# A change to a kernel

A Trainium2 kernel in raw Bass. Each change is traced through the code before it is run; then its result is given, and at the end why.

## The kernel

This version passes the check below. Parts that the changes do not touch are left out, as marked.

~~~python
import concourse.bass as bass
from concourse import mybir
from contextlib import ExitStack, contextmanager
F32 = mybir.dt.float32
F16 = mybir.dt.float16
I32 = mybir.dt.int32
ALU = mybir.AluOpType
ACT = mybir.ActivationFunctionType
AX_X = mybir.AxisListType.X
P = 128
WEIGHT_SCALE = 64.0
ROUND = 1.5 * 2.0**23
EPS = 1e-05
@contextmanager
def stage_semaphores(nc, name):
    held = []
    def sem(n):
        held.append(nc.alloc_semaphore(name=f"{name}_{n}"))
        return held[-1]
    yield sem
# ... lines 21 to 34 left out
def free(engine, semaphore, value):
    if not (isinstance(value, int) and value <= 0):
        engine.wait_ge(semaphore, value)
def each(engine, n, body):
    body(0)
    with engine.Fori(1, n) as m:
        body(m)
def staggered(engine, count, *steps):
    ahead, behind = max(d for _, d in steps), -min(d for _, d in steps)
    def pair(m):
        for p in range(2):
            for step, distance in steps:
                j = p + distance
                if not isinstance(m, int) or 0 <= 2 * m + j < count:
                    step(m + j // 2, j % 2)
    start, end = 1 + (behind + 1) // 2, (count - ahead) // 2
    for m in range(-((ahead + 1) // 2), start):
        pair(m)
    with engine.Fori(start, end) as m:
        pair(m)
    for m in range(end, (count + behind + 1) // 2):
        pair(m)
def layernorm_scales(dve, order, x_all, stats, mean_var, var, rstd, rtmp, s_var, s_root):
    V = dve
    T = x_all.shape[1]
    for t in range(T):
        order.tick(V.bn_stats(stats[:, t, :], x_all[:, t, :]))
    order.wait()
    for t in range(T):
        order.tick(V.bn_aggr(mean_var[:, t, :], stats[:, t, :]))
    order.wait()
    V.tensor_scalar(var[:], mean_var[:, :, 1], EPS, None, ALU.add).then_inc(s_var, 1)
    dve.wait_ge(s_root, 1)
    order(V.reciprocal(rstd[:], rstd[:]))
    order(V.tensor_tensor(rtmp[:], rstd[:], rstd[:], ALU.mult))
    order(V.tensor_tensor(rtmp[:], rtmp[:], var[:], ALU.mult))
    order(V.tensor_scalar(rtmp[:], rtmp[:], -0.5, 1.5, ALU.mult, ALU.add))
    order(V.tensor_tensor(rstd[:], rstd[:], rtmp[:], ALU.mult))
def broadcast_rows(ap, rows, n):
    return bass.AP(tensor=ap.tensor, offset=ap.offset, ap=[[0, rows], [1, n]])
def experts(nc, name, x, gate_source, wg, bg, w1, b1, w2, b2, x_sum, normed, choices, capacity):
    tokens, D = x.shape
    E = wg.shape[1]
    F = w1.shape[2]
    T, DC, FC = tokens // P, D // P, F // P
# ... lines 80 to 86 stand in the diff
    CHUNK = 1024
    CPE = 2 * DC * F // CHUNK
    assert DC * F == FC * D and CPE == 4 and DC == 2 and FC == 8
    GC = 2
    with ExitStack() as ctx:
        sem = ctx.enter_context(stage_semaphores(nc, name))
        def sb(n, shape, dt):
            return ctx.enter_context(nc.sbuf_tensor(f"{name}_{n}", shape, dt))
        def pb(n, shape, dt):
            return ctx.enter_context(nc.psum_tensor(f"{name}_{n}", shape, dt))
        w_hi = sb("w_hi", [P, E, CPE, CHUNK], F16)
        w_lo = sb("w_lo", [P, E, CPE, CHUNK], F16)
        staged = [sb(f"staged{c}", [P, CHUNK], F32) for c in range(CPE)]
        x_all = sb("x_all", [P, T, D], F32)
        flat = x_all[:].rearrange("p t d -> p (t d)")
        h32 = flat[:, 0:FC * R]
        at = FC * R
        parts = flat[:, at:at + 2 * FC * R].bitcast(F16)
        h_hi, h_lo = ([parts[:, (2 * i + p) * FC * R:(2 * i + p + 1) * FC * R].rearrange("p (c t) -> p c t", c=FC)
                       for p in range(2)] for i in range(2))
# ... lines 107 to 115 stand in the diff
        b2_all = sb("b2_all", [P, E, D], F32)
        wg_sb = sb("wg_sb", [P, DC, E], F32)
        bg_sb = sb("bg_sb", [P, E], F32)
        ident = sb("ident", [P, P], F32)
        before = sb("before", [P, P], F16)
        ones = sb("ones", [P, P], F16)
        expert_no = sb("expert_no", [P, E], F32)
        lane_no = sb("lane_no", [P, P], F32)
        pad_row = sb("pad_row", [P, 1], F32)
        token_1 = sb("token_1", [P, T], F32)
        stats = sb("stats", [P, T, 6], F32)
        mean_var = sb("mean_var", [P, T, 2], F32)
        rstd = sb("rstd", [P, T], F32)
        rtmp = sb("rtmp", [P, T], F32)
        logits = sb("logits", [P, T, E], F32)
        work = sb("work", [P, T, E], F32)
        onehot = [sb(f"onehot{c}", [P, T, E], F32) for c in range(choices)]
        oh16 = sb("oh16", [P, T, E], F16)
        best = [sb(f"best{c}", [P, T], F32) for c in range(choices)]
        first = sb("first", [P, T], F32)
        weight = [sb(f"weight{c}", [P, T], F32) for c in range(choices)]
        total = sb("total", [P, E, T], F32)
        running = sb("running", [P, E, T], F32)
        one_t = sb("one_t", [P, T], F32)
        tiles_of = sb("tiles_of", [P, E], F32)
        start_of = sb("start_of", [P, E], F32)
        ends_of = sb("ends_of", [P, E], F32)
        slot_div = [sb(f"slot_div{c}", [P, T], F32) for c in range(choices)]
        slot_mod = [sb(f"slot_mod{c}", [P, T], F32) for c in range(choices)]
        pick_lane = [sb(f"pick_lane{p}", [P, P], F32) for p in range(2)]
        pick_tile = [sb(f"pick_tile{p}", [P, 2, NS], F32) for p in range(2)]
        row_f = sb("row_f", [P, NS], F32)
        pad_f = sb("pad_f", [P, NS], F32)
        row_of_slot = sb("row_of_slot", [P, NS], I32)
# ... lines 150 to 156 stand in the diff
        y_ps = [pb(f"y_ps{p}", [P, 512], F32) for p in range(2)]
        s_x = [sem(f"x_quarter{q}_loaded") for q in range(4)]; s_small = sem("small_loaded"); s_gate_in = [sem(f"gate_in{p}_loaded") for p in range(2)]
        s_staged = [sem(f"staged{c}_loaded") for c in range(CPE)]
        s_hi = sem("w_hi_done"); s_split = sem("w_split")
        s_const = sem("constants"); s_pool = sem("pool_order"); s_dve = sem("dve_order"); s_act = sem("act_order")
        s_var = sem("variances"); s_root = sem("roots"); s_normed = sem("normed"); s_stored = sem("normed_stored"); s_begun = sem("x_sum_begun")
        s_go = sem("pool_goes_on")
        s_b1 = sem("b1_transposed"); s_b1T = sem("b1T_ready")
        s_tr = [sem(f"gate_transposed{p}") for p in range(2)]; s_trc = [sem(f"gateT{p}_ready") for p in range(2)]
        s_lg = [sem(f"logits_from{p}") for p in range(2)]
        s_diff = sem("exp_in"); s_exp = sem("exp_out")
        s_oh = sem("onehots"); s_count = sem("counts")
# ... lines 169 to 182 stand in the diff
            x_tiles = x.rearrange("(t p) d -> p t d", p=P)
            for q in range(4):
                n = T // 4
                sp.dma_start(x_all[:, q * n:(q + 1) * n, :], x_tiles[:, q * n:(q + 1) * n, :]).then_inc(s_x[q], 16)
            sp.dma_start(wg_sb[:], wg.rearrange("(c p) e -> p c e", p=P)).then_inc(s_small, 16)
            if bg is not None:
                sp.dma_start(bg_sb[:], broadcast_rows(bg, P, E)).then_inc(s_small, 16)
            sp.dma_start(b1_rows[:], b1.rearrange("e (c f) -> (e c) f", f=P)).then_inc(s_small, 16)
            sp.dma_start(b2_all[:].rearrange("p e d -> p (e d)"), broadcast_rows(b2, P, E * D)).then_inc(s_small, 16)
            def load_expert(e):
                w1_e = w1[e].rearrange("(c p) f -> p c f", p=P)
                w2_e = w2[e].rearrange("(c p) d -> p c d", p=P)
                for c in range(CPE):
                    if not (isinstance(e, int) and e == 0):
                        sp.wait_ge(s_split, (e - 1) * CPE + c + 1)
                    if c < 2:
                        sp.dma_start(staged[c][:], w1_e[:, c, :]).then_inc(s_staged[c], 16)
                    else:
                        sp.dma_start(staged[c][:].rearrange("p (c d) -> p c d", d=D),
                                     w2_e[:, (c - 2) * 4:(c - 1) * 4, :]).then_inc(s_staged[c], 16)
            if gate_source is not None:
                g_tiles = gate_source.rearrange("(t p) d -> p t d", p=P)
                for p in range(2):
                    sp.dma_start(gate_in[p][:], g_tiles[:, p * GC:(p + 1) * GC, :]).then_inc(s_gate_in[p], 16)
                load_expert(0)
                with sp.Fori(1, T // GC // 2) as m:
                    for p in range(2):
                        for k in range(GC):
                            sp.wait_ge(s_tr[k], 2 * m - 1 + p)
                        sp.dma_start(gate_in[p][:], g_tiles[:, bass.ds((2 * m + p) * GC, GC), :]).then_inc(s_gate_in[p], 16)
            else:
                load_expert(0)
            sp.wait_ge(s_normed, 1)
            n_tiles = normed[0:tokens].rearrange("(t p) d -> p t d", p=P)
            sp.dma_start(n_tiles, x_all[:]).then_inc(s_stored, 16)
            sp.dma_start(normed[tokens:tokens + P], x_all[:, 0, :]).then_inc(s_stored, 16)
            with sp.Fori(1, E) as e:
                load_expert(e)
            for k in range(2):
                sp.wait_ge(s_added[k], 16 * NT)
        @block.gpsimd
        def _(pool):
            order = Order(pool, s_pool)
            order(nc.gpsimd.memset(ident[:], 0.0))
            order(nc.gpsimd.memset(before[:], 1.0))
            nc.gpsimd.memset(ones[:], 1.0).then_inc(s_const, 1)
            nc.gpsimd.memset(one_t[:], 1.0).then_inc(s_const, 1)
            nc.gpsimd.affine_select(out=ident[:], in_=ident[:], compare_op=ALU.not_equal, fill=1.0, base=0,
                                    pattern=[[-1, P]], channel_multiplier=1).then_inc(s_const, 1)
            nc.gpsimd.affine_select(out=before[:], in_=before[:], compare_op=ALU.is_gt, fill=0.0, base=0,
                                    pattern=[[1, P]], channel_multiplier=-1).then_inc(s_const, 1)
            kw = dict(allow_small_or_imprecise_dtypes=True)
            nc.gpsimd.iota(expert_no[:], pattern=[[1, E]], base=0, channel_multiplier=0, **kw).then_inc(s_const, 1)
# ... lines 236 to 274 stand in the diff
            c, r = divmod(fc * D, CHUNK)
            return w[:, bass.ds(e, 1), 2 + c, r:r + D].rearrange("p a f -> p (a f)")
        @block.tensor
        def _(pe):
            pe.wait_ge(s_const, 8)
            pe.wait_ge(s_small, 48 + 16 * (bg is not None))
            nc.tensor.transpose(y_ps[0][:, 0:E * FC], b1_rows[:], ident[0:E * FC, 0:E * FC]).then_inc(s_b1, 1)
            lg = y_ps[1]
            if gate_source is None:
                pe.wait_ge(s_normed, 1)
            def gate_transpose(m, k, p):
                free(pe, s_trc[p], m * GC + k // 2)
                if gate_source is not None:
                    g = k // GC
                    if k % GC == 0:
                        pe.wait_ge(s_gate_in[g], 16 * (m + 1))
                    src = gate_in[g][:, k % GC, :]
                    for c in range(DC):
                        last = nc.tensor.transpose(xT_ps[p][:, c * P:(c + 1) * P], src[:, c * P:(c + 1) * P], ident[:])
                    last.then_inc(s_tr[p], 1)
                else:
                    for c in range(DC):
                        src = x_all[:, bass.ds(2 * GC * m + k, 1), c * P:(c + 1) * P].rearrange("p a d -> p (a d)") if not isinstance(m, int) else x_all[:, 2 * GC * m + k, c * P:(c + 1) * P]
                        last = nc.tensor.transpose(xT_ps[p][:, c * P:(c + 1) * P], src, ident[:])
                    last.then_inc(s_tr[p], 1)
            def gate_logits(m, k, p):
                pe.wait_ge(s_trc[p], m * GC + k // 2 + 1)
                t = 2 * GC * m + k
                for c in range(DC):
                    last = nc.tensor.matmul(lg[:, bass.ds(t * E, E)], gateT[p][:, c, :], wg_sb[:, c, :],
                                            start=(c == 0), stop=(c == DC - 1))
                last.then_inc(s_lg[p], 1)
            if gate_source is not None:
                def gate_tiles(m):
                    for k in range(2 * GC):
                        gate_transpose(m, k, k % 2)
                        if k % 2:
                            gate_logits(m, k - 1, 0)
                            gate_logits(m, k, 1)
                each(pe, T // GC // 2, gate_tiles)
            else:
                for m in range(T // GC // 2):
                    for k in range(2 * GC):
                        gate_transpose(m, k, k % 2)
                        if k % 2:
                            gate_logits(m, k - 1, 0)
                            gate_logits(m, k, 1)
            pe.wait_ge(s_oh, 1)
            pairs = oh16[:].rearrange("p t e -> p (t e)")
            nc.tensor.matmul(h_ps[:, 0, 0:T * E], before[:], pairs, start=True, stop=True)
            nc.tensor.matmul(h_ps[:, 1, 0:T * E], ones[:], pairs, start=True, stop=True).then_inc(s_count, 1)
            rounds = T * choices
            table = h_ps[:, 2, 0:2 * NS]
            def pick(m, p, start, stop):
                pe.wait_ge(s_pick[p], m + 1)
                nc.tensor.matmul(table, pick_lane[p][:], pick_tile[p][:].rearrange("p a n -> p (a n)"),
                                 start=start, stop=stop, skip_group_check=True).then_inc(s_picked[p], 1)
            pick(0, 0, True, False)
            pick(0, 1, False, False)
            with pe.Fori(1, rounds // 2 - 1) as m:
                for p in range(2):
# ... lines 336 to 343 stand in the diff
                    pe.wait_ge(s_xl[p], m)
# ... lines 345 to 351 stand in the diff
            def layer1(m, p, e, fc):
                b, q = divmod(fc, 2)
                if fc == 0:
                    pe.wait_ge(s_xl[p], m + 1)
                if q == 0:
                    free(pe, s_h32[1 - p], 4 * (m - 1 + p) + b + 1)
                out = h_ps[:, b, q * R:(q + 1) * R]
                for c in range(DC):
                    hi, lo = w1_at(w_hi, e, c, fc), w1_at(w_lo, e, c, fc)
                    nc.tensor.matmul(out, hi, xT_hi[p][:, c, :], start=(c == 0), stop=False)
                    nc.tensor.matmul(out, hi, xT_lo[p][:, c, :], start=False, stop=False)
                    last = nc.tensor.matmul(out, lo, xT_hi[p][:, c, :], start=False, stop=(c == DC - 1))
                if q == 1:
                    last.then_inc(s_h[p], 1)
            def layer2(m, p, e, fc):
                if fc % 2 == 0:
                    pe.wait_ge(s_hl[p], 4 * m + 1 + fc // 2)
                if fc == 0:
                    free(pe, s_yb[p], m)
                hi, lo = w2_at(w_hi, e, fc), w2_at(w_lo, e, fc)
                for k in range(2):
                    out = y_ps[p][:, k * D:(k + 1) * D]
                    rows = slice(k * P, (k + 1) * P)
                    nc.tensor.matmul(out, h_hi[p][:, fc, rows], hi, start=(fc == 0 and k == 0), stop=False, skip_group_check=True)
                    nc.tensor.matmul(out, h_hi[p][:, fc, rows], lo, start=False, stop=False, skip_group_check=True)
# ... lines 377 to 389 stand in the diff
                        layer1(m, p, e, fc)
                        if e_before is not None:
                            layer2(m - 1 + p, 1 - p, e_before, fc)
# ... lines 393 to 404 stand in the diff
            for c in range(CPE):
                act.wait_ge(s_staged[c], 16 * (e + 1))
                nc.scalar.activation(w_hi[:, e, c, :], staged[c][:], ACT.Copy, scale=WEIGHT_SCALE).then_inc(s_hi, 1)
        @block.scalar
        def _(act):
            if gate_source is not None:
                act.dma_start(x_sum[0:tokens], x).then_inc(s_begun, 16)
                act.dma_start(x_sum[tokens:tokens + P], x[0:P]).then_inc(s_begun, 16)
            act.wait_ge(s_var, 1)
            nc.scalar.activation(rstd[:], rtmp[:], ACT.Sqrt).then_inc(s_root, 1)
            act.wait_ge(s_b1, 1)
            nc.scalar.activation(b1T[:], y_ps[0][:, 0:E * FC], ACT.Copy).then_inc(s_b1T, 1)
            split_hi(act, 0)
            def gate_copy(n, p):
                act.wait_ge(s_tr[p], n + 1)
                if not (isinstance(n, int) and n == 0):
                    act.wait_ge(s_lg[p], n)
                nc.scalar.activation(gateT[p].rearrange("p c t -> p (c t)"), xT_ps[p][:, 0:D], ACT.Copy).then_inc(s_trc[p], 1)
            gate_copy(0, 0)
            gate_copy(0, 1)
            with act.Fori(1, T // 2) as n:
                for p in range(2):
                    gate_copy(n, p)
            act.wait_ge(s_diff, 1)
            if choices == 2:
                nc.scalar.activation(weight[1][:], rtmp[:], ACT.Exp).then_inc(s_exp, 1)
            else:
                nc.scalar.activation(work[:], work[:], ACT.Exp).then_inc(s_exp, 1)
            def x_high(m, p):
                act.wait_ge(s_xt[p], m + 1)
                free(act, s_h[p], 4 * m)
                nc.scalar.activation(xT_hi[p][:].rearrange("p c t -> p (c t)"), xT_ps[p][:], ACT.Copy).then_inc(s_xh[p], 1)
            def hidden(m, p, i):
                e = act.value_load(expert_of_tile[0:1, bass.ds(i, 1)], min_val=0, max_val=E - 1)
                for b in range(4):
                    act.wait_ge(s_h[p], 4 * m + b + 1)
                    free(act, s_hl[1 - p], 4 * (m - 1 + p) + b + 1)
                    for q in range(2):
                        fc = 2 * b + q
                        last = nc.scalar.activation(h32[:, fc * R:(fc + 1) * R], h_ps[:, b, q * R:(q + 1) * R],
                                                    ACT.Relu, bias=b1T[:, bass.ds(e * FC + fc, 1)], scale=1 / WEIGHT_SCALE)
# ... lines 446 to 458 stand in the diff
            x_high(M - 1, 1)
            hidden(M - 1, 0, NT - 2)
            hidden(M - 1, 1, NT - 1)
        def split_lo(dve, e):
            for c in range(CPE):
                dve.wait_ge(s_hi, e * CPE + c + 1)
                nc.vector.scalar_tensor_tensor(w_lo[:, e, c, :], staged[c][:], WEIGHT_SCALE, w_hi[:, e, c, :],
                                               ALU.mult, ALU.subtract).then_inc(s_split, 1)
        @block.vector
        def _(dve):
            V = nc.vector
            order = Order(dve, s_dve)
            for t in range(T):
                if t % (T // 4) == 0:
                    dve.wait_ge(s_x[t // (T // 4)], 16)
                order.tick(V.bn_stats(stats[:, t, :], x_all[:, t, :]))
            order.wait()
            for t in range(T):
                order.tick(V.bn_aggr(mean_var[:, t, :], stats[:, t, :]))
            order.wait()
            V.tensor_scalar(rtmp[:], mean_var[:, :, 1], EPS, None, ALU.add).then_inc(s_var, 1)
            dve.wait_ge(s_root, 1)
            order(V.reciprocal(rstd[:], rstd[:]))
            order(V.tensor_tensor(first[:], rstd[:], rstd[:], ALU.mult))
            order(V.tensor_tensor(first[:], first[:], rtmp[:], ALU.mult))
            order(V.tensor_scalar(first[:], first[:], -0.5, 1.5, ALU.mult, ALU.add))
            order(V.tensor_tensor(rstd[:], rstd[:], first[:], ALU.mult))
            for t in range(T):
                order.tick(V.tensor_scalar(x_all[:, t, :], x_all[:, t, :], mean_var[:, t, 0:1], rstd[:, t:t + 1],
                                           ALU.subtract, ALU.mult))
            order.wait()
            V.nop().then_inc(s_normed, 1)
            split_lo(dve, 0)
            def by_expert(ap):
                return ap.unsqueeze(2).to_broadcast([P, T, E])
# ... lines 494 to 558 left out
            order(V.tensor_scalar(expert_f[:], lane_no[:, 0:NT], start_of[:, 1:2], None, ALU.is_ge))
            for e in range(2, E):
                order(V.scalar_tensor_tensor(expert_f[:], lane_no[:, 0:NT], start_of[:, e:e + 1], expert_f[:],
                                             ALU.is_ge, ALU.add))
            order(V.tensor_copy(expert_of_tile[:], expert_f[:]))
            def picks(m, p, c, t):
                free(dve, s_picked[p], m)
# ... lines 566 to 570 left out
            if choices == 2:
                picks(0, 0, 0, 0)
                picks(0, 1, 1, 0)
                with dve.Fori(1, T) as t:
                    for c in range(2):
                        picks(t, c, c, t)
            else:
                picks(0, 0, 0, 0)
                picks(0, 1, 0, 1)
                with dve.Fori(1, T // 2) as m:
                    for p in range(2):
                        picks(m, p, 0, 2 * m + p)
            for p in range(2):
                dve.wait_ge(s_picked[p], T * choices // 2)
            table = h_ps[:, 2, 0:2 * NS]
            order(V.tensor_scalar(pad_f[:], table[:, 0:NS], 0.0, pad_row[:], ALU.is_equal, ALU.mult))
            order(V.scalar_tensor_tensor(row_f[:], table[:, 0:NS], -1.0, pad_f[:], ALU.add, ALU.add))
            order(V.tensor_copy(row_of_slot[:], row_f[:]))
            order(V.tensor_copy(weight_of_slot[:], table[:, NS:2 * NS]))
            V.nop().then_inc(s_table, 1)
            def x_low(m, p):
                dve.wait_ge(s_xh[p], m + 1)
                V.tensor_tensor(xT_lo[p][:].rearrange("p c t -> p (c t)"), xT_ps[p][:],
                                xT_hi[p][:].rearrange("p c t -> p (c t)"), ALU.subtract).then_inc(s_xl[p], 1)
            def hidden_split(m, p):
                for b in range(4):
                    dve.wait_ge(s_h32[p], 4 * m + b + 1)
                    if b == 0:
                        free(dve, s_l2[p], m)
                    part = h32[:, b * 2 * R:(b + 1) * 2 * R]
                    hi, lo = (h[p][:, 2 * b:2 * b + 2, :].rearrange("p c t -> p (c t)") for h in (h_hi, h_lo))
                    V.tensor_copy(hi, part).then_inc(s_hh[p], 1)
                    dve.wait_ge(s_hh[p], 4 * m + b + 1)
                    V.tensor_tensor(lo, part, hi, ALU.subtract).then_inc(s_hl[p], 1)
            def result(m, p, i):
                e = dve.value_load(expert_of_tile[0:1, bass.ds(i, 1)], min_val=0, max_val=E - 1)
                dve.wait_ge(s_l2[p], m + 1)
                free(dve, s_added[1], 16 * (2 * m + p - 1))
                V.scalar_tensor_tensor(y[p], y_ps[p][:].rearrange("p (k d) -> p k d", k=2), 1 / WEIGHT_SCALE,
                                       b2_all[:, bass.ds(e, 1), :].to_broadcast([P, 2, D]), ALU.mult, ALU.add).then_inc(s_yb[p], 1)
                dve.wait_ge(s_yb[p], m + 1)
                for k in range(2):
# ... lines 613 to 619 stand in the diff
                    x_low(m + p, 1 - p)
# ... lines 621 to 627 stand in the diff
                    result(m - 1 + p, 1 - p, 2 * m + p - 1)
            x_low(M - 1, 1)
            hidden_split(M - 1, 0)
            result(M - 2, 1, NT - 3)
            hidden_split(M - 1, 1)
            result(M - 1, 0, NT - 2)
            result(M - 1, 1, NT - 1)
def this(engine, semaphores, m, p):
    engine.wait_ge(semaphores[p], m + 1)
def last(engine, semaphores, m, p):
    free(engine, semaphores[1 - p], m + p)
def attention(nc, name, x_all, x_sum, context, mask, wq, bq, wk, bk, wv, bv, wo, bo):
    B = x_all.shape[1]
    D = x_all.shape[2]
    DC = D // P
    H = 16
    DK = D // H
    HC = H // 2
    V1 = DK + 1
    QS = WEIGHT_SCALE * float(DK) ** 0.5
    assert D == 2 * P and DK == 16
    with ExitStack() as ctx:
        sem = ctx.enter_context(stage_semaphores(nc, name))
        def sb(n, shape, dt):
            return ctx.enter_context(nc.sbuf_tensor(f"{name}_{n}", shape, dt))
        def pb(n, shape, dt):
            return ctx.enter_context(nc.psum_tensor(f"{name}_{n}", shape, dt))
        def two(n):
            return [sem(f"{n}_{p}") for p in range(2)]
        c_in = [sb(f"c_in{p}", [P, D], F32) for p in range(2)]
        w_rows = sb("w_rows", [P, 4, DC, D], F32)
        wT_hi = sb("wT_hi", [P, 4, DC, D], F16)
        wT_lo = sb("wT_lo", [P, 4, DC, D], F16)
        kvT_hi = sb("kvT_hi", [P, DC, 2 * D], F16)
        kvT_lo = sb("kvT_lo", [P, DC, 2 * D], F16)
        biases = sb("biases", [P, 4, D], F32)
        mask_sb = sb("mask_sb", [P, P], I32)
        masked = sb("masked", [P, P], I32)
        tiny = sb("tiny", [P, P], F32)
        ident = sb("ident", [P, P], F32)
# ... lines 668 to 690 left out
        S = pb("S", [P, 2, HC, P], F32)
# ... lines 692 to 694 left out
        s_x = sem("x_loaded"); s_c = two("context_loaded"); s_w = sem("weights_loaded")
        s_pool = sem("pool_order"); s_dve = sem("dve_order"); s_const = sem("constants")
        s_var = sem("variance"); s_root = sem("root"); s_prep = sem("dve_prepared")
# ... lines 698 to 711 left out
        s_go = sem("dve_goes_on")
        M = B // 2
        def slots(engine, slot):
            def run(group, i):
                def on(step, distance, *args):
                    j = i + distance
                    if isinstance(group, int) and not 0 <= 4 * group + j < B:
# ... lines 719 to 726 left out
            with engine.Fori(first, last_) as group:
# ... lines 728 to 733 left out
        def _(sp):
            sp.dma_start(x_all[:], x_sum.rearrange("(t p) d -> p t d", p=P)).then_inc(s_x, 16)
# ... lines 736 to 740 left out
            def load(m):
                for p in range(2):
                    free(sp, s_tp[p], m)
                    sp.dma_start(c_in[p][:], context[bass.ds((2 * m + p) * P, P), :]).then_inc(s_c[p], 16)
            each(sp, M, load)
        @block.gpsimd
        def _(pool):
            order = Order(pool, s_pool)
            order(nc.gpsimd.memset(ident[:], 0.0))
            order(nc.gpsimd.memset(ident16[:], 0.0))
            for i in (ident, ident16):
# ... lines 752 to 771 left out
            each(pool, M, pair)
        @block.tensor
        def _(pe):
            pe.wait_ge(s_const, 7)
            pe.wait_ge(s_w, 16 * 9)
            for i in range(4):
# ... lines 778 to 780 left out
                for r in range(DC):
                    for c in range(DC):
                        mm = nc.tensor.transpose(front[p][:, (c * DC + r) * P:(c * DC + r + 1) * P],
                                                 w_rows[:, i, r, c * P:(c + 1) * P], ident[:])
                mm.then_inc(s_wt[p], 1)
            pe.wait_ge(s_prep, 1)
            def front_in(m, p, i):
# ... lines 788 to 790 left out
                for c in range(DC):
                    nc.tensor.transpose(front[0][:, c * P:(c + 1) * P], xn[:, c * P:(c + 1) * P], ident[:])
                for c in range(DC):
                    mm = nc.tensor.transpose(front[0][:, (2 + c) * P:(3 + c) * P], c_in[p][:, c * P:(c + 1) * P], ident[:])
# ... lines 795 to 823 left out
            def scores(m, p, i, r):
# ... lines 825 to 828 left out
                rows = slice(64 * r, 64 * r + 64)
                for c in range(HC):
                    mm = nc.tensor.matmul(S[:, r, c, :], qT[p][rows, c, :], kT[p][rows, c, :], start=True, stop=True)
                mm.then_inc(s_s[r][p], 1)
            def prob_transposes(m, p, i, r):
                this(pe, s_exp[r], m, p)
                for c in range(HC):
                    mm = nc.tensor.transpose(S[:, r, c, :], prob[:, r * HC + c, :], ident[:])
# ... lines 837 to 847 left out
            def out_transposes(m, p, i):
                this(pe, s_o, m, p)
                last(pe, s_done, m, p)
                for c in range(DC):
                    mm = nc.tensor.transpose(oT_ps[:, c * P:(c + 1) * P], o32[:, c * P:(c + 1) * P], ident[:])
# ... lines 853 to 921 left out
        def _(dve):
# ... lines 923 to 959 left out
            def softmax_shift(m, p, i, r):
                this(dve, s_s[r], m, p)
                wide = [P, HC, P]
                dve.sem_inc(s_go)
# ... lines 964 to 1001 left out
            for p in range(2):
                dve.wait_ge(s_done[p], M)
def gated_ffn(nc, name, x_all, w_gate, w_up, w_down, up_raw, out):
    T, D = x_all.shape[1], x_all.shape[2]
    tokens = T * P
    I = w_gate.shape[0]
# ... lines 1008 to 1018 left out
    with ExitStack() as ctx:
        sem = ctx.enter_context(stage_semaphores(nc, name))
        def sb(n, shape, dt):
            return ctx.enter_context(nc.sbuf_tensor(f"{name}_{n}", shape, dt))
        def pb(n, shape, dt):
            return ctx.enter_context(nc.psum_tensor(f"{name}_{n}", shape, dt))
        def two(n):
            return [sem(f"{n}_{p}") for p in range(2)]
# ... lines 1027 to 1029 left out
        W = IC * D
        rows = [flat[:, T * D + i * W:T * D + (i + 1) * W] for i in range(3)]
# ... lines 1032 to 1038 left out
        ident = sb("ident", [P, P], F32)
# ... lines 1040 to 1062 left out
        s_w = [sem(f"rows{i}_loaded") for i in range(3)]
        s_const = sem("constants"); s_pool = sem("pool_order"); s_dve = sem("dve_order")
        s_var = sem("variance"); s_root = sem("root")
        s_deq = sem("weights_dequantised"); s_wt = two("weights_transposed"); s_wh = two("weights_hi"); s_wl = two("weights_lo")
        s_big = sem("largest_ready"); s_red = sem("largest_reduced"); s_scale = sem("scales_ready")
        s_t = two("x_rounded"); s_q = two("x_quantised"); s_qt = two("x_transposed"); s_qh = two("yT_hi_ready"); s_ql = two("yT_lo_ready")
        s_pr = [sem(f"product_in_bank{i}") for i in range(BANKS)]; s_ev = [sem(f"bank{i}_copied") for i in range(BANKS)]
        s_mx = [sem(f"bank{i}_max_taken") for i in range(BANKS)]
# ... lines 1071 to 1085 left out
        s_go = sem("act_goes_on")
        block = ctx.enter_context(nc.Block())
        @block.sync
        def _(sp):
            for i, w in enumerate((w_gate, w_up)):
                sp.dma_start(rows[i].rearrange("p (c d) -> p c d", d=D), w.rearrange("(c p) d -> p c d", p=P)).then_inc(s_w[i], 16)
            sp.dma_start(rows[2].rearrange("p (c i) -> p c i", i=I), w_down.rearrange("(c p) i -> p c i", p=P)).then_inc(s_w[2], 16)
# ... lines 1093 to 1101 left out
            def up_in(m):
                for p in range(2):
                    free(sp, s_3["tu"][p], m)
# ... lines 1105 to 1114 left out
        def _(pool):
            order = Order(pool, s_pool)
            order(nc.gpsimd.memset(ident[:], 0.0))
            nc.gpsimd.affine_select(out=ident[:], in_=ident[:], compare_op=ALU.not_equal, fill=1.0, base=0,
# ... lines 1119 to 1135 left out
        def _(pe):
            pe.wait_ge(s_const, 3)
            def weights(i, n, parts):
# ... lines 1139 to 1141 left out
                for j, part in enumerate(parts):
                    mm = nc.tensor.transpose(ps[p][:, j * P:(j + 1) * P], part, ident[:])
# ... lines 1144 to 1150 left out
            def tokens_in(m, p):
                this(pe, s_q, m, p)
                free(pe, s_ql[p], m)
                for t in range(2):
                    for c in range(DC):
                        mm = nc.tensor.transpose(ps[2 + p][:, (2 * c + t) * P:(2 * c + t + 1) * P],
                                                 work[0][p][:, t * D + c * P:t * D + (c + 1) * P], ident[:])
# ... lines 1158 to 1165 left out
            def products(g):
                y_at = [[y[:, c, bass.ds(g * N, N)] for c in range(DC)] for y in (yT_hi, yT_lo)]
                for k in range(NP):
                    b = k % BANKS
                    free(pe, s_ev[b], (NP // BANKS) * g + k // BANKS)
# ... lines 1171 to 1178 left out
            def down_products(m):
                for p in range(2):
                    this(pe, s_4["lo"], m, p)
                    free(pe, s_4["out"][p], m)
# ... lines 1183 to 1190 left out
        def _(act):
# ... lines 1192 to 1204 left out
            def round_input(m, p):
                free(act, s_qt[p], m)
                act.sem_inc(s_go)
                A.activation(work[0][p][:, 0:2 * D], flat[:, bass.ds((2 * m + p) * 2 * D, 2 * D)], ACT.Identity,
                             bias=round_c[:], scale=to_int[:, 0:1]).then_inc(s_t[p], 1)
            def input_high(m, p):
                this(act, s_qt, m, p)
                act.sem_inc(s_go)
# ... lines 1213 to 1216 left out
            def copy_products(g):
                for k in range(NP):
# ... lines 1219 to 1222 left out
                    else:
                        c = k - IC
                        free(act, s_us[c % 2], 16 * ((IC // 2) * g + c // 2))
                        if c >= 2:
                            act.wait_ge(s_mx[(k - 2) % BANKS], (NP // BANKS) * g + (k - 2) // BANKS + 1)
                        else:
                            k2 = NP - 2 + c
                            free(act, s_mx[k2 % BANKS], (NP // BANKS) * (g - 1) + k2 // BANKS + 1)
# ... lines 1231 to 1234 left out
            def round_gate(m, p):
                free(act, s_2["sig"][p], m)
                act.sem_inc(s_go)
                part = flat[:, bass.ds((2 * m + p) * CB, CB)]
                A.activation(work[0][p][:], part, ACT.Identity, bias=round_c[:], scale=to_int[:, 1:2]).then_inc(s_2["t"][p], 1)
            def sigmoid(m, p):
                this(act, s_2["int"], m, p)
                free(act, s_2["product"][p], m)
                act.sem_inc(s_go)
# ... lines 1244 to 1249 left out
            def scale_up_steps(m):
                for p in range(2):
                    part = flat[:, bass.ds((2 * m + p) * CB, CB)]
                    free(act, s_3["int"][p], m)
                    act.sem_inc(s_go)
                    A.activation(work[0][p][:], part, ACT.Identity, bias=round_c[:], scale=to_int[:, 3:4]).then_inc(s_3["t"][p], 1)
                    free(act, s_3["product"][p], m)
# ... lines 1257 to 1261 left out
            def round_product(m, p):
                free(act, s_4["int"][p], m)
                act.sem_inc(s_go)
                A.activation(work[0][p][:, 0:IC * P].rearrange("p (c t) -> p c t", c=IC), act_all[:, :, bass.ds((2 * m + p) * P, P)],
                             ACT.Identity, bias=round_c[:], scale=to_int[:, 4:5]).then_inc(s_4["t"][p], 1)
            def product_high(m, p):
                this(act, s_4["int"], m, p)
                free(act, s_4["product"][p], m)
# ... lines 1270 to 1272 left out
        def _(dve):
# ... lines 1274 to 1283 left out
            for i in range(3):
                dve.wait_ge(s_w[i], 16)
                blocks = rows[i].rearrange("p (b k) -> p b k", k=BLOCK)
# ... lines 1287 to 1381 left out
            def product_integers(m, p):
                this(dve, s_4["t"], m, p)
                free(dve, s_4["lo"][p], m)
# ... lines 1385 to 1389 left out
            def add_to_x(m, p):
                this(dve, s_4["product"], m, p)
                free(dve, s_4["stored"][p], 16 * m)
# ... lines 1393 to 1395 left out
def two_layers(nc, x, context, mask, e2, e1, attn, ffn, out):
    tokens, D = x.shape
    E = e1["wg"].shape[1]
    I = ffn["w_gate"].shape[0]
    x_sum = nc.dram_tensor("x_sum", (tokens + P, D), F32, kind="Internal").ap()
    normed = nc.dram_tensor("normed", (tokens + P, D), F32, kind="Internal").ap()
    up_raw = nc.dram_tensor("up_raw", (P, I // P, tokens), F32, kind="Internal").ap()
    experts(nc, "top2", x, context, e2["wg"], e2["bg"], e2["w1"], e2["b1"], e2["w2"], e2["b2"], x_sum, normed, 2, None)
    experts(nc, "top1", x_sum[0:tokens], None, e1["wg"], None, e1["w1"], e1["b1"], e1["w2"], e1["b2"], x_sum, normed, 1,
            tokens // E)
    with nc.sbuf_tensor("x_held", [P, tokens // P, D], F32) as x_held:
        attention(nc, "attn", x_held, x_sum[0:tokens], context, mask, **attn)
# ... lines 1408 to 1414 left out
def kernel(**inputs):
# ... lines 1416 to 1426 left out
    rows = [t.rearrange("b s d -> (b s) d") for t in (a["x"], a["ctx_1024"], out)]
    two_layers(nc, rows[0], rows[1], a["mask_1x1xSxS2_ik1"],
# ... lines 1429 to 1433 left out
               rows[2])
    result = run_bass_kernel_spmd(nc, [arrays], core_ids=[0])
    return result.results[0]["out"]
~~~

## The check

Each version is built for the chip and then run in the instruction-level simulator with its race detector on. The run must end, and the outputs must be finite and agree with the reference within bounds. A version can fail by a data race, a semaphore race, a deadlock, NaN or inf, wrong values, a read of memory that it has not written, or a refusal by the build. The simulator fills memory that was never written with NaN and refuses most reads of bytes that still belong to an earlier tile. The race detector takes semaphore waits and drains, with what follows from them, as order. Queue order serves between TensorE's matmuls and transposes, except in the row-tile case below; on another engine it does not order a compute instruction's write after an earlier compute instruction's read, whatever the distance. It also counts as data races, when nothing orders them, two engines on one PSUM bank and 32-partition quadrant, reads included; two matmuls from different row tiles of one tiling mode into one bank and quadrant; and two Pool instructions in which different Q7 cores both read or both write the same 16 partitions, the cores being counted from each operand's start partition. A wait on an engine's compute instruction covers its earlier compute instructions. Most reads of SBUF or PSUM bytes last written under another tensor's name are refused, padding included.

## Change 1, to the kernel above

~~~diff
--- before.py
+++ after.py
@@ -80,7 +80,7 @@
     R = 2 * P
     if capacity is None:
         NT = (choices * tokens + E * (R - 1)) // R
-        NT += NT % 2
+        NT += -NT % 4
     else:
         NT = E * capacity // R
     NS = 2 * NT
@@ -107,9 +107,11 @@
         at += 2 * FC * R
         xg, y = ([flat[:, at + (2 * i + p) * 2 * D:at + (2 * i + p + 1) * 2 * D].rearrange("p (k d) -> p k d", k=2)
                   for p in range(2)] for i in range(2))
+        AHEAD = 4
         xT_hi = [sb(f"xT_hi{p}", [P, DC, R], F16) for p in range(2)]
         xT_lo = [sb(f"xT_lo{p}", [P, DC, R], F16) for p in range(2)]
         gate_in = [sb(f"gate_in{p}", [P, GC, D], F32) for p in range(2)]
+        xg = xg + [gate_in[p][:] for p in range(2)]
         gateT = [xT_hi[p][:].rearrange("p c t -> p (c t)").bitcast(F32).rearrange("p (c t) -> p c t", c=DC) for p in range(2)]
         b1_rows = sb("b1_rows", [E * FC, P], F32)
         b1T = sb("b1T", [P, E * FC], F32)
@@ -150,7 +152,7 @@
         weight_of_slot = sb("weight_of_slot", [P, NS], F32)
         expert_f = sb("expert_f", [P, NT], F32)
         expert_of_tile = sb("expert_of_tile", [P, NT], I32)
-        rows_in = [[sb(f"rows_in{p}{k}", [P, 1], I32) for k in range(2)] for p in range(2)]
+        rows_in = [[sb(f"rows_in{p}{k}", [P, 1], I32) for k in range(2)] for p in range(AHEAD)]
         rows_out = [sb(f"rows_out{p}", [P, 1], I32) for p in range(2)]
         xT_ps = [pb(f"xT_ps{p}", [P, 512], F32) for p in range(2)]
         h_ps = pb("h_ps", [P, 4, 512], F32)
@@ -169,14 +171,16 @@
         s_pick = [sem(f"picks{p}_ready") for p in range(2)]; s_picked = [sem(f"picks{p}_used") for p in range(2)]
         s_table = sem("tables_ready")
         s_rows_in = [sem(f"rows_in{p}_copied") for p in range(2)]; s_rows_out = [sem(f"rows_out{p}_copied") for p in range(2)]
-        s_xg = [sem(f"xg{p}_gathered") for p in range(2)]; s_xt = [sem(f"xT{p}_transposed") for p in range(2)]
+        s_xg = [sem(f"xg{b}_gathered") for b in range(AHEAD)]; s_xt = [sem(f"xT{p}_transposed") for p in range(2)]
         s_xh = [sem(f"xT_hi{p}_ready") for p in range(2)]; s_xl = [sem(f"xT_lo{p}_ready") for p in range(2)]
         s_h = [sem(f"h{p}_banks") for p in range(2)]; s_h32 = [sem(f"h32_{p}_ready") for p in range(2)]
         s_hh = [sem(f"h_hi{p}_ready") for p in range(2)]; s_hl = [sem(f"h_lo{p}_ready") for p in range(2)]
         s_l2 = [sem(f"y_ps{p}_ready") for p in range(2)]; s_yb = [sem(f"y{p}_biased") for p in range(2)]; s_y = [sem(f"y{p}_ready") for p in range(2)]
         s_added = [sem(f"y{p}_added") for p in range(2)]
         M = NT // 2
-        HEAD = 4
+        Q = NT // AHEAD
+        HEAD = 2
+        assert NT % AHEAD == 0 and HEAD * AHEAD >= E
         block = ctx.enter_context(nc.Block())
         @block.sync
         def _(sp):
@@ -236,39 +240,44 @@
             nc.gpsimd.iota(lane_no[:], pattern=[[1, P]], base=0, channel_multiplier=0, **kw).then_inc(s_const, 1)
             nc.gpsimd.iota(pad_row[:], pattern=[[1, 1]], base=tokens + 1, channel_multiplier=1, **kw).then_inc(s_const, 1)
             nc.gpsimd.iota(token_1[:], pattern=[[P, T]], base=1, channel_multiplier=1, **kw).then_inc(s_const, 1)
-            def gather(m, p):
-                free(pool, s_xt[p], m)
-                for k in range(2):
-                    rows = rows_in[p][k]
-                    nc.gpsimd.tensor_copy(rows[:], row_of_slot[:, bass.ds(4 * m + 2 * p + k, 1)]).then_inc(s_rows_in[p], 1)
-                    pool.wait_ge(s_rows_in[p], 2 * m + k + 1)
-                    pool.sem_inc(s_go)
-                    nc.gpsimd.indirect_dma_start(out=xg[p][:, k, :], out_offset=None, in_=normed,
-                                                 in_offset=bass.IndirectOffsetOnAxis(ap=rows[:, 0:1], axis=0)
-                                                 ).then_inc(s_xg[p], 16)
-            def add(m, p):
-                for k in range(2):
-                    free(pool, s_added[1 - k], 16 * (2 * m + p + k))
-                    nc.gpsimd.tensor_copy(rows_out[k][:], row_of_slot[:, bass.ds(4 * m + 2 * p + k, 1)]).then_inc(s_rows_out[k], 1)
-                    pool.wait_ge(s_rows_out[k], 2 * m + p + 1)
-                    pool.wait_ge(s_y[p], m + 1)
-                    pool.sem_inc(s_go)
-                    nc.gpsimd.indirect_dma_start(out=x_sum, out_offset=bass.IndirectOffsetOnAxis(ap=rows_out[k][:, 0:1], axis=0),
-                                                 in_=y[p][:, k, :], in_offset=None, compute_op=ALU.add).then_inc(s_added[k], 16)
+            def gather(q, i, k):
+                q, i = q + i // AHEAD, i % AHEAD
+                m, p = 2 * q + i // 2, i % 2
+                free(pool, s_xt[p], m - 1)
+                rows = rows_in[i][k]
+                nc.gpsimd.tensor_copy(rows[:], row_of_slot[:, bass.ds(4 * m + 2 * p + k, 1)]).then_inc(s_rows_in[p], 1)
+                pool.wait_ge(s_rows_in[p], 2 * m + k + 1)
+                pool.sem_inc(s_go)
+                nc.gpsimd.indirect_dma_start(out=xg[i][:, k, :], out_offset=None, in_=normed,
+                                             in_offset=bass.IndirectOffsetOnAxis(ap=rows[:, 0:1], axis=0)
+                                             ).then_inc(s_xg[i], 16)
+            def add(q, i, k):
+                m, p = 2 * q + i // 2, i % 2
+                free(pool, s_added[1 - k], 16 * (4 * q + i + k))
+                nc.gpsimd.tensor_copy(rows_out[k][:], row_of_slot[:, bass.ds(4 * m + 2 * p + k, 1)]).then_inc(s_rows_out[k], 1)
+                pool.wait_ge(s_rows_out[k], 4 * q + i + 1)
+                pool.wait_ge(s_y[p], m + 1)
+                pool.sem_inc(s_go)
+                nc.gpsimd.indirect_dma_start(out=x_sum, out_offset=bass.IndirectOffsetOnAxis(ap=rows_out[k][:, 0:1], axis=0),
+                                             in_=y[p][:, k, :], in_offset=None, compute_op=ALU.add).then_inc(s_added[k], 16)
+            def add_and_gather(q):
+                for i in range(AHEAD):
+                    for k in range(2):
+                        add(q, i, k)
+                        gather(q + 1, i, k)
             pool.wait_ge(s_table, 1)
             pool.wait_ge(s_stored, 32)
-            for m in range(2):
-                for p in range(2):
-                    gather(m, p)
+            for i in range(AHEAD):
+                for k in range(2):
+                    gather(0, i, k)
             if gate_source is not None:
                 pool.wait_ge(s_begun, 32)
-            with pool.Fori(2, M) as m:
-                for p in range(2):
-                    gather(m, p)
-                    add(m - 2, p)
-            for m in range(M - 2, M):
-                for p in range(2):
-                    add(m, p)
+            add_and_gather(0)
+            with pool.Fori(1, Q - 1) as q:
+                add_and_gather(q)
+            for i in range(AHEAD):
+                for k in range(2):
+                    add(Q - 1, i, k)
         def w1_at(w, e, dc, fc):
             return w[:, bass.ds(e, 1), dc, fc * P:(fc + 1) * P].rearrange("p a f -> p (a f)")
         def w2_at(w, e, fc):
@@ -336,8 +345,10 @@
                     pick(m, p, False, False)
             pick(rounds // 2 - 1, 0, False, False)
             pick(rounds // 2 - 1, 1, False, True)
-            def transpose_in(m, p):
-                pe.wait_ge(s_xg[p], 32 * (m + 1))
+            def transpose_in(q, i):
+                q, i = q + i // AHEAD, i % AHEAD
+                m, p = 2 * q + i // 2, i % 2
+                pe.wait_ge(s_xg[i], 32 * (q + 1))
                 if isinstance(m, int) and m == 0:
                     pe.wait_ge(s_table, 1)
                 else:
@@ -345,7 +356,7 @@
                 for c in range(DC):
                     for k in range(2):
                         last = nc.tensor.transpose(xT_ps[p][:, c * R + k * P:c * R + (k + 1) * P],
-                                                   xg[p][:, k, c * P:(c + 1) * P], ident[:])
+                                                   xg[i][:, k, c * P:(c + 1) * P], ident[:])
                 last.then_inc(s_xt[p], 1)
             def expert(i):
                 return pe.value_load(expert_of_tile[0:1, bass.ds(i, 1)], min_val=0, max_val=E - 1)
@@ -377,13 +388,14 @@
                     last = nc.tensor.matmul(out, h_lo[p][:, fc, rows], hi, start=False, stop=(fc == FC - 1), skip_group_check=True)
                 if fc == FC - 1:
                     last.then_inc(s_l2[p], 1)
-            def tiles(m, experts_split, more=True):
-                first_tile = isinstance(m, int) and m == 0
-                e_before = None if first_tile else expert(2 * m - 1)
-                for p in range(2):
-                    e = expert(2 * m + p)
-                    if more or p == 0:
-                        transpose_in(m + p, 1 - p)
+            def tiles(q, experts_split, more=True):
+                first_tile = isinstance(q, int) and q == 0
+                e_before = None if first_tile else expert(AHEAD * q - 1)
+                for i in range(AHEAD):
+                    m, p = 2 * q + i // 2, i % 2
+                    e = expert(AHEAD * q + i)
+                    if more or i + 1 < AHEAD:
+                        transpose_in(q, i + 1)
                     if not experts_split:
                         pe.wait_ge(s_split, (e + 1) * CPE)
                     for fc in range(FC):
@@ -393,12 +405,12 @@
                     e_before = e
                 return e_before
             transpose_in(0, 0)
-            for m in range(HEAD):
-                tiles(m, False)
+            for q in range(HEAD):
+                tiles(q, False)
             pe.wait_ge(s_split, E * CPE)
-            with pe.Fori(HEAD, M - 1) as m:
-                tiles(m, True)
-            e = tiles(M - 1, True, more=False)
+            with pe.Fori(HEAD, Q - 1) as q:
+                tiles(q, True)
+            e = tiles(Q - 1, True, more=False)
             for fc in range(FC):
                 layer2(M - 1, 1, e, fc)
         def split_hi(act, e):
@@ -446,13 +458,13 @@
                     last.then_inc(s_h32[p], 1)
             act.wait_ge(s_table, 1)
             x_high(0, 0)
-            for m in range(HEAD):
+            for m in range(2 * HEAD):
                 for p in range(2):
                     if 0 < 2 * m + p < E:
                         split_hi(act, 2 * m + p)
                     x_high(m + p, 1 - p)
                     hidden(m, p, 2 * m + p)
-            with act.Fori(HEAD, M - 1) as m:
+            with act.Fori(2 * HEAD, M - 1) as m:
                 for p in range(2):
                     x_high(m + p, 1 - p)
                     hidden(m, p, 2 * m + p)
@@ -613,7 +625,7 @@
                     last = V.tensor_scalar(y[p][:, k, :], y[p][:, k, :], weight_of_slot[:, bass.ds(2 * i + k, 1)], None, ALU.mult)
                 last.then_inc(s_y[p], 1)
             x_low(0, 0)
-            for m in range(HEAD):
+            for m in range(2 * HEAD):
                 for p in range(2):
                     if 0 < 2 * m + p < E:
                         split_lo(dve, 2 * m + p)
@@ -621,7 +633,7 @@
                     hidden_split(m, p)
                     if m + p > 0:
                         result(m - 1 + p, 1 - p, 2 * m + p - 1)
-            with dve.Fori(HEAD, M - 1) as m:
+            with dve.Fori(2 * HEAD, M - 1) as m:
                 for p in range(2):
                     x_low(m + p, 1 - p)
                     hidden_split(m, p)
~~~

### Trace

1. The hunks in order:
 - `NT += -NT % 4` rounds the tile count up to a multiple of 4; this reaches NS, NT and the table width.
 - `AHEAD = 4`; `xg` grows to four buffers, the last two being `gate_in[0]` and `gate_in[1]`.
 - `rows_in` has 4 × 2 tensors.
 - `s_xg` has four semaphores; `Q = NT // AHEAD`, `HEAD = 2`, and a new assert.
 - Pool: `gather(q, i, k)` and `add(q, i, k)`, interleaved by `add_and_gather`.
 - PE: `transpose_in(q, i)` reads `xg[i]`; `tiles(q, ...)` covers four tiles.
 - ACT and DVE: the prologue is `range(2 * HEAD)` and the loop starts at `2 * HEAD`.

2. Shapes. The flat region needs 2048 + 4096 + 2048 = 8192 words of T·256, so T ≥ 32. E is not printed; the old head of 8 tiles that split experts, and E·FC ≤ 128 rows, fit E = 8. With E = 8, `w_hi`, `w_lo` and `staged` take 144 KiB, so T = 64 cannot fit and T = 32 is the fitting case. Top2: (8192 + 8·255)//256 = 39. Old rounding gives 40; `-39 % 4` is 1, giving 40 as well. Top1: 8·512//256 = 16. Q is 10 and 4. The assert sees 0 remainders and 2·4 ≥ 8. The table is 4·40 = 160 columns, inside one bank.

3. Space is tight for those sizes, so bytes per partition:
 - Weights and stages: 131072 + 16384 = 147456; x_all gives 180224; xT_hi/lo 184320; gate_in 188416.
 - b1_rows, b1T and b2_all 197376; wg and bg 197472; ident, before, ones, expert_no and lane_no 199040; pad_row and token_1 199172.
 - stats, mean_var, rstd and rtmp 200452; logits, work, onehot and oh16 205060; best, first and weight 205700; total and running 207748; one_t and three [P, E] 207972; slot_div/mod 208484.
 - pick_lane and pick_tile 210788; four [P, 80] 212068; expert_f and expert_of_tile 212388.
 - Row tensors: 24 bytes before, 40 after, so 212428.

 The Trainium skill's SBUF page leaves about 208 KiB after the descriptor scratch. With each small tensor padded to 32 bytes, the total is 212388 + 28 + 10·32 = 212736, still a little below. Reusing `gate_in` is what avoids 4 KiB more. It fits, with E and T inferred.

4. Do the new buffers have the right form? `gate_in` is [P, GC=2, D] F32, and `xg[i][:, k, :]` is [P, 256], like the old halves. Four pairs of row-index tensors match i = 0..3. The PE transposes SBUF F32 with `ident`, as before.

5. Can gathers into `gate_in` meet its old use? In top2, SP fills it and PE reads it after `pe.wait_ge(s_gate_in[g], 16 * (m + 1))`. Every filled tile is transposed before the `before`/`ones` matmuls and the picks. DVE waits `s_picked[p], T * choices // 2` and only then increments s_table; Pool has `pool.wait_ge(s_table, 1)` ahead of the first gather. A wait on PE's pick covers PE's earlier transposes. In top1 nobody fills it: the first writer is the gather and the first reader is `transpose_in` behind `pe.wait_ge(s_xg[i], 32 * (q + 1))`. The name is the same tensor's own. No unwritten byte: k = 0 and 1 cover both halves.

6. Buffer reuse. gather(1, 0, k) has m = 2 and waits s_xt[0] ≥ 1, the transposition of tile 0, whose buffer is xg[0]. gather(1, 3, k): m = 3, s_xt[1] ≥ 2, tile 3. Middle, gather(5, 2, k): m = 11, s_xt[0] ≥ 10; tile 18 has m = 9 and is the tenth increment. Prologue: m − 1 is −1 or 0, so `free` skips it. The off-by-one from the old `m` is exactly the doubled distance.

7. `rows_in[i][k]` is overwritten by the Pool copy while the earlier indirect DMA may read it? That DMA is complete: PE transposed tile 4(q−1)+i only after s_xg[i] ≥ 32q, both halves, and Pool waited for that transpose. Two DMAs share s_xg[i]; the DMA page warns about partial counts, but the only wait is for the full 32 of the round, and the next round begins after the transpose.

8. s_rows_in[p] counts. For p = 0: (q,0,0) → 4q+1, (q,0,1) → 4q+2, (q,2,0) with m = 2q+1 → 4q+3, then 4q+4. Each wait follows its own increment, so nothing later can meet it.

9. Adds. 2m + p equals 4q + i. add of tile j, k = 0 waits s_added[1] ≥ 16j; k = 1 waits s_added[0] ≥ 16(j+1). Before tile j's copy into rows_out[0], tile j−1's k = 0 DMA was awaited by its k = 1 step; rows_out[1] is freed by k = 0's wait. Scatter-adds stay strictly serial. `s_rows_out[k]` ≥ j+1 is the count. SP ends at 16·NT.

10. Deadlock by the new Pool order? Pool issues gather(j+4) after add(j), which needs s_y for tile j. That needs layer2 of tile j, run on PE beside layer1 of tile j+1, after transposing j+2. Tile j+2 was gathered after add(j−2). DVE's result for tile j needs adds through j−2 only. Pool's gather waits for tile j's transpose, long past. No cycle.

11. PE indices. transpose_in(0, 0) runs alone; tiles(0) calls i = 1 (m = 0, table wait), 2 (m = 1, s_xl[0] ≥ 1), 3, then 4, which becomes q = 1, i = 0, m = 2, s_xl[0] ≥ 2: tile 2's x_low, xT_ps[0]'s last reader. Its own x_low happens while PE runs tile 2 or 3, so it is reachable. layer2(m − 1 + p, 1 − p): i = 2 gives (2q, 1), tile 4q+1; i = 3 gives (2q+1, 0). Right. The last tile skips i = 4, and `layer2(M - 1, 1, e, fc)` closes.

12. Trip counts. Top1: PE heads 0,1, loop 2, tail 3; ACT and DVE heads m 0..3, loop 4..6, tail M−1 = 7; Pool heads 0, loop 1..2, tail adds 3, and gathers reach q = 3. All 16 tiles are served. Top2: Pool loop 1..8, tail 9. Expert splitting still covers 8 tiles on ACT, DVE and PE, with the all-experts wait after it.

13. Semaphores: about 70 in the stage, against the 256 on the core, of which some are reserved. PE loop bodies hold five `value_load`s instead of three; the register budget is not shown.

14. Nothing found fails. The riskiest new access is the gather into `gate_in`, closed by `pool.wait_ge(s_table, 1)`, and reuse of xg[i], closed by `free(pool, s_xt[p], m - 1)`. What remains is the narrow SBUF total and PE registers. The forecast is a pass.

Verdict before the run: it passes the check (chance of passing: 89 in 100).

### Result

The version passed the check. It also gave the right result on a Trainium2 chip.

## Why change 1 passed

A near version failed with a data race:

~~~text
RaceCondition: Single-core race (core 0)
WRITE(top2_rows_in00) without proper synchronization with prior op READ(top2_rows_in00) that updates top2_xg0_gathered to 16, but this WRITE only waited on top2_xg0_gathered >= 0.
Prior Instruction I-160 :  PL DMACopy out=[dt.float32@top2_x_all_set+6144:[[8192, 128], [1, 256]]] in=[dt.float32@normed_set:[[256, 4224], [1, 256]], dt.int32@top2_rows_in00_set:[[1, 128], [1, 1]], R[Pool_last_index_158]] queue=qPoolDynamic mode=Copy oob_is_err=True cce_op=AluOpType.bypass single_packet=False ant_dge_precooked=False  update:S[top2_xg0_gathered]+=16
[cut]
~~~

From that version to this one:

~~~diff
--- before.py
+++ after.py
@@ -153,5 +153,5 @@
         expert_f = sb("expert_f", [P, NT], F32)
         expert_of_tile = sb("expert_of_tile", [P, NT], I32)
-        rows_in = [[sb(f"rows_in{p}{k}", [P, 1], I32) for k in range(2)] for p in range(2)]
+        rows_in = [[sb(f"rows_in{p}{k}", [P, 1], I32) for k in range(2)] for p in range(AHEAD)]
         rows_out = [sb(f"rows_out{p}", [P, 1], I32) for p in range(2)]
         xT_ps = [pb(f"xT_ps{p}", [P, 512], F32) for p in range(2)]
@@ -245,5 +245,5 @@
                 m, p = 2 * q + i // 2, i % 2
                 free(pool, s_xt[p], m - 1)
-                rows = rows_in[p][k]
+                rows = rows_in[i][k]
                 nc.gpsimd.tensor_copy(rows[:], row_of_slot[:, bass.ds(4 * m + 2 * p + k, 1)]).then_inc(s_rows_in[p], 1)
                 pool.wait_ge(s_rows_in[p], 2 * m + k + 1)
~~~

The easiest place to break was the row-index tensor of a gather. `free(pool, s_xt[p], m - 1)` waits for nothing at m = 0 or 1, so in the prologue Pool issues tiles 0 to 3 with no completion wait between them. The rule comes from the message: a compute write over the row-index tensor of an indirect DMA must wait until that DMA has raised its semaphore. The Trainium skill's DMA page also makes the completion semaphore the ordering available.

With `rows = rows_in[p][k]`, gather(0, 2, 0) has m = 1, p = 0, so its copy overwrites `rows_in00` while tile 0's gather may still read it. The message gives that DMA's read, its update of `top2_xg0_gathered` to 16 and a wait of only >= 0. The part shown does not print the writer, but that copy is the only later write of `rows_in00` that comes before any wait on `s_xt[0]`.

`rows_in[i][k]` over `range(AHEAD)` gives tile 2 its own tensor. The first reuse is tile 4, where m = 2 waits for `s_xt[0]` >= 1; PE raises that only after `pe.wait_ge(s_xg[i], 32 * (q + 1))`, so both halves' DMAs have completed. The kernel before the change kept two sets safely because its wait was `free(pool, s_xt[p], m)`. The near version on a chip: not run.

The trace in hindsight. The forecast was right. Step 7 decided it: it took reuse of `rows_in[i][k]` to be one round apart and closed it through `s_xt` and `s_xg`. Step 6 had noted that the prologue skips the wait, but the trace never said that this is why four sets are needed.

Step 11 is false in "Its own x_low happens while PE runs tile 2 or 3": layer1 of tile 2 at fc 0 waits for `s_xl[0]` >= 2, so tile 2's `x_low` precedes its first layer1 matmul.

Steps 2 and 3 inferred E and T. The message's 8192-word rows and 4224 rows of `normed` confirm T = 32; E = 8 stays inferred. The pass settles the doubts about SBUF space and PE registers for the build.

To carry over. When a change deepens a prefetch by loosening a reuse wait, check that every buffer the wait protected, index tensors of indirect DMAs included, has as many copies as the new depth, starting with the prologue where the wait is skipped.
